# A change to a kernel

A Trainium2 kernel in Tile for eight cores. Each change is traced through the code before it is run; then its result is given, and at the end why.

## The reference

~~~python
import numpy as np
import jax
import jax.numpy as jnp
def _softmax(x, axis=-1):
    return jax.nn.softmax(x, axis=axis)
def _gelu(x):
    return jax.nn.gelu(x, approximate=True)
def _silu(x):
    return jax.nn.silu(x)
def _sigmoid(x):
    return jax.nn.sigmoid(x)
def _layernorm(x, axis=-1, eps=1e-05):
    m = jnp.mean(x, axis=axis, keepdims=True)
    v = jnp.var(x, axis=axis, keepdims=True)
    return (x - m) / jnp.sqrt(v + eps)
def _scatter_add(tgt, idx, src, axis=0):
    return tgt.at[idx].add(src)
def _segment_sum(src, seg, n):
    return jax.ops.segment_sum(src, seg, n)
kernel_name = 'mk_adaln_d1_jaxref_r4_15fa87'
def setup_float32(seed: int=0):
    np.random.seed(seed)
    _w = jnp.asarray
    def _L0_attn_setup():
        import jax, jax.numpy as jnp
        import numpy as np
        import math
        B, L, D, H = (32, 128, 1024, 32)
        HD = D // H
        key = jax.random.key(0)
        ks = jax.random.split(key, 9)
        s = 1.0 / math.sqrt(D)
        return {'x': jax.random.normal(ks[0], (B, L, D), jnp.float32), 'Wq': jax.random.normal(ks[1], (D, D), jnp.float32) * s, 'bq': jax.random.normal(ks[2], (D,), jnp.float32) * s, 'Wk': jax.random.normal(ks[3], (D, D), jnp.float32) * s, 'bk': jax.random.normal(ks[4], (D,), jnp.float32) * s, 'Wv': jax.random.normal(ks[5], (D, D), jnp.float32) * s, 'bv': jax.random.normal(ks[6], (D,), jnp.float32) * s, 'Wo': jax.random.normal(ks[7], (D, D), jnp.float32) * s, 'bo': jax.random.normal(ks[8], (D,), jnp.float32) * s}
    _L0_attn_in = _L0_attn_setup()
    def _L0_ffn_setup():
        import jax, jax.numpy as jnp
        import numpy as np
        LORA_SCALE = 16.0 / jnp.sqrt(16.0)
        TOP_K = 2
        key = jax.random.key(0)
        k1, k2, k3, k4 = jax.random.split(key, 4)
        B_, S, D, O, E, R = (4, 512, 1024, 1024, 4, 16)
        x = jax.random.normal(k1, (B_, S, D), dtype=jnp.float32)
        router_w = jax.random.normal(k2, (E, D), dtype=jnp.float32) * 0.02
        A = jax.random.normal(k3, (E, R, D), dtype=jnp.float32) * 0.02
        B = jax.random.normal(k4, (O,), dtype=jnp.float32)
        B = jax.random.normal(k4, (E, O, R), dtype=jnp.float32) * 0.02
        return {'x': x, 'router_w': router_w, 'A': A, 'B': B}
    _L0_ffn_in = _L0_ffn_setup()
    _L0_c = _w((lambda *s: np.random.randn(*s).astype(np.float32) * 0.05)(4, 1024))
    _L0_wmod = _w((lambda *s: np.random.randn(*s).astype(np.float32) * 0.05)(1024, 6 * 1024) * 1024 ** (-0.5))
    _d = {'L0_attn_x': _L0_attn_in['x'], 'L0_attn_Wq': _L0_attn_in['Wq'], 'L0_attn_bq': _L0_attn_in['bq'], 'L0_attn_Wk': _L0_attn_in['Wk'], 'L0_attn_bk': _L0_attn_in['bk'], 'L0_attn_Wv': _L0_attn_in['Wv'], 'L0_attn_bv': _L0_attn_in['bv'], 'L0_attn_Wo': _L0_attn_in['Wo'], 'L0_attn_bo': _L0_attn_in['bo'], 'L0_ffn_router_w': _L0_ffn_in['router_w'], 'L0_ffn_A': _L0_ffn_in['A'], 'L0_ffn_B': _L0_ffn_in['B'], 'L0_c': _L0_c, 'L0_wmod': _L0_wmod}
    _x0 = _d['L0_attn_x']
    _d['L0_attn_x'] = jax.random.normal(jax.random.fold_in(jax.random.key(0), 1), (4, 1024, 1024), dtype=_x0.dtype)
    del _x0
    return _d
def reference_float32(L0_attn_x, L0_attn_Wq, L0_attn_bq, L0_attn_Wk, L0_attn_bk, L0_attn_Wv, L0_attn_bv, L0_attn_Wo, L0_attn_bo, L0_ffn_router_w, L0_ffn_A, L0_ffn_B, L0_c, L0_wmod):
    def _L0_attn_ref(x, Wq, bq, Wk, bk, Wv, bv, Wo, bo):
        import jax, jax.numpy as jnp
        import numpy as np
        import math
        B, L, D, H = (32, 128, 1024, 32)
        HD = D // H
        b, l, d = x.shape
        h, hd = (H, HD)
        q = (x @ Wq.T + bq).reshape(b, l, h, hd).transpose(0, 2, 1, 3)
        k = (x @ Wk.T + bk).reshape(b, l, h, hd).transpose(0, 2, 1, 3)
        v = (x @ Wv.T + bv).reshape(b, l, h, hd).transpose(0, 2, 1, 3)
        scores = jnp.einsum('bhqd,bhkd->bhqk', q, k) / math.sqrt(hd)
        causal = jnp.tril(jnp.ones((l, l), bool))
        scores = jnp.where(causal, scores, -jnp.inf)
        att = jax.nn.softmax(scores, axis=-1)
        out = jnp.einsum('bhqk,bhkd->bhqd', att, v)
        out = out.transpose(0, 2, 1, 3).reshape(b, l, d)
        return out @ Wo.T + bo
    def _L0_ffn_ref(x, router_w, A, B):
        import jax, jax.numpy as jnp
        import numpy as np
        LORA_SCALE = 16.0 / jnp.sqrt(16.0)
        TOP_K = 2
        D = x.shape[-1]
        flat = x.reshape(-1, D)
        logits = flat @ router_w.T
        topk_vals, topk_idx = jax.lax.top_k(logits, TOP_K)
        sparse = jnp.full_like(logits, -jnp.inf)
        rows = jnp.arange(logits.shape[0])[:, None]
        sparse = sparse.at[rows, topk_idx].set(topk_vals)
        gates = jax.nn.softmax(sparse, axis=-1)
        mid = jnp.einsum('tf,erf->ter', flat, A)
        all_deltas = jnp.einsum('ter,eor->teo', mid, B) * LORA_SCALE
        delta = jnp.einsum('te,teo->to', gates, all_deltas)
        return delta.reshape(*x.shape[:-1], -1)
    x = L0_attn_x
    mod = (_silu(L0_c) @ L0_wmod).reshape(L0_c.shape[0], 6, 1, -1)
    sa, ca, ga, sb, cb, gb = (mod[:, 0], mod[:, 1], mod[:, 2], mod[:, 3], mod[:, 4], mod[:, 5])
    ga = (2 * (ga >= 0) - 1) * jnp.maximum(jnp.abs(ga), 0.25)
    gb = (2 * (gb >= 0) - 1) * jnp.maximum(jnp.abs(gb), 0.25)
    h = _layernorm(x, axis=-1) * (1 + ca) + sa
    x = x + ga * _L0_attn_ref(h, L0_attn_Wq, L0_attn_bq, L0_attn_Wk, L0_attn_bk, L0_attn_Wv, L0_attn_bv, L0_attn_Wo, L0_attn_bo)
    h = _layernorm(x, axis=-1) * (1 + cb) + sb
    x = x + gb * _L0_ffn_ref(h, L0_ffn_router_w, L0_ffn_A, L0_ffn_B)
    return x
_drawn_inputs = setup_float32
def setup_float32(seed=0):
    import zlib
    import numpy as np
    out = dict(_drawn_inputs(seed))
    spreads = {}
    factors = {'L0_attn_bq': 61.738, 'L0_attn_bk': 64.0, 'L0_attn_bv': 6.779, 'L0_attn_bo': 7.477}
    for name, (base, spread) in spreads.items():
        noise = np.random.default_rng([zlib.crc32(name.encode()), seed]).standard_normal(out[name].shape)
        drawn = base * np.exp(spread * noise) if base else spread * noise
        out[name] = jnp.asarray(drawn.astype(out[name].dtype))
    for name, factor in factors.items():
        out[name] = (out[name] * factor).astype(out[name].dtype)
    return out
def setup_inputs():
    return {k: jnp.asarray(v).astype(jnp.bfloat16) for k, v in setup_float32(0).items()}
def reference(**inputs):
    out = reference_float32(**{k: v.astype(jnp.float32) for k, v in inputs.items()})
    return jax.tree.map(lambda v: v.astype(jnp.bfloat16), out)
~~~

## The kernel

This version passes the check below. Parts that the changes do not touch are left out, as marked.

~~~python
import concourse.bass as bass
from concourse import mybir
from concourse.masks import make_identity
A = mybir.AluOpType
ET = mybir.EngineType
AF = mybir.ActivationFunctionType
BF = mybir.dt.bfloat16
F32 = mybir.dt.float32
G8 = [list(range(8))]
def input_shard_spec():
    return {}
NC = 4
LORA_SCALE = 4.0
ALL_OK = 16.0 * 8 * 128
SHIFT = 40.0
SUM_MIN, SUM_MAX = 2.0 ** -103, 2.0 ** 3
EPS = 1e-5
def kernel(tc, ins, outs):
    nc = tc.nc
    V, S, G, T, SY = nc.vector, nc.scalar, nc.gpsimd, nc.tensor, nc.sync
    x_in = ins["L0_attn_x"]
    out = outs[0]
# ... lines 23 to 29 left out
    batch_v = V.snap(pid_v // 2)
    from contextlib import ExitStack
    with ExitStack() as outer:
        const = outer.enter_context(tc.sbuf_pool(name="const", bufs=1))
        st = ExitStack()
        E = st.enter_context
        keep = E(tc.sbuf_pool(name="keep", bufs=1))
        work = E(tc.sbuf_pool(name="work", bufs=2))
        ppool = E(tc.sbuf_pool(name="ppool", bufs=5))
        small = E(tc.sbuf_pool(name="small", bufs=4))
        dram = E(tc.tile_pool(name="dram", bufs=1, space=bass.MemoryType.DRAM))
        psS = E(tc.psum_pool(name="psS", bufs=2))
        psA = E(tc.psum_pool(name="psA", bufs=2))
        psM = E(tc.psum_pool(name="psM", bufs=2))
        woT = keep.tile([128, 8, 8, 128], BF, name="woT")
        modall = const.tile([128, 8, 24], F32, name="modall")
        at_recv = {}
        for c in range(NC):
            for g in range(4):
                if c < NC - 1:
                    at_recv[c, g] = dram.tile([8, 128, 256], BF, name=f"atr{c}{g}")
                else:
                    at_recv[c, g] = keep.tile([128, 8, 256], BF, name=f"atr{c}{g}")
        o_recv = [keep.tile([128, 8, 1024], BF, name=f"or{c}") for c in range(3)]
        okall = const.tile([128, 8, 1], F32, name="okall")
        flags = const.tile([128, 16], F32, name="flags")
        flag_i = const.tile([1, 1], mybir.dt.int32, name="flag_i")
        shared = [modall[:], woT[:], okall[:]] + [at_recv[c, g][:] for c in range(NC) for g in range(4)]
        shared += [o[:] for o in o_recv]
        cc = E(tc.collective(replica_groups=G8, shared_outs=shared, sems=3 + 4 * NC + NC + 1))
        sem_mod = cc.sems[0]
        sem_at = {(c, g): cc.sems[1 + c * 4 + g] for c in range(NC) for g in range(4)}
        sem_wo, sem_ok = cc.sems[-1], cc.sems[-2]
        sem_o = [cc.sems[1 + 4 * NC + c] for c in range(NC + 1)]
        head = ExitStack()
        head.enter_context(tc.manual_schedule(engines={ET.PE, ET.Activation, ET.Pool, ET.DVE}))
        S.preload_act_table_set("natural_log_exp_and_others")
        ident = const.tile([128, 128], BF, name="ident")
        make_identity(nc, ident[:])
        ones = const.tile([128, 128], BF, name="ones")
        V.memset(ones[:], 1.0)
        shift = const.tile([128, 1], F32, name="shift")
        V.memset(shift[:], -SHIFT)
        ln50 = const.tile([128, 1], F32, name="ln50")
        V.memset(ln50[:], 50 * 0.6931471805599453)
        eps = const.tile([128, 1], F32, name="eps")
        V.memset(eps[:], EPS)
        c32 = const.tile([32, 128], BF, name="c32")
        SY.dma_start(out=c32[:], in_=ins["L0_c"].rearrange("b (k p) -> (b k) p", p=128))
        or1f, or2f, or3f = [o[:].rearrange("p a b -> p (a b)") for o in o_recv]
        wmod = or2f[:, 0:6144].rearrange("p (k n) -> p k n", k=8)
        ar_raw = or2f[0:68, 6144:7168]
        b_raw = or2f[:, 7168:7680].rearrange("p (o e r) -> p o e r", o=8, e=4)
        wraw = {"q": or1f[:, 0:4096], "k": or1f[:, 4096:8192], "v": or3f[:, 0:4096]}
        wraw = {nm: w.rearrange("p (m d) -> p m d", m=4) for nm, w in wraw.items()}
        wo_raw = or3f[:, 4096:5120]
        dg = or3f[:, 5120:6144].rearrange("p (o c) -> p o c", o=8)
        sbB = or3f[:, 6144:7168].rearrange("p (o c) -> p o c", o=8)
        xt = {}
        def load_x(c):
            xt[c] = work.tile([128, 2, 1024], BF, name="xt")
            SY.dma_start(out=xt[c][:], in_=x_in[bass.ds(batch_s, 1), c * 256:(c + 1) * 256, :].rearrange("o (t p) d -> p (o t) d", p=128))
        def load_w(nm):
            for h in range(2):
                SY.dma_start(out=wraw[nm][:, :, h * 512:(h + 1) * 512],
                             in_=ins[f"L0_attn_W{nm}"][bass.ds(half_s * 512, 512), h * 512:(h + 1) * 512].rearrange("(m p) d -> p m d", p=128))
        load_w("q")
        brow = const.tile([4, 128], BF, name="brow")
        SY.dma_start(out=brow[:], in_=ins["L0_attn_bq"][bass.ds(half_s * 512, 512)].rearrange("(k p) -> k p", p=128))
        bvrow = const.tile([1, 512], BF, name="bvrow")
        SY.dma_start(out=bvrow[:], in_=ins["L0_attn_bv"][bass.ds(half_s * 512, 512)][None, :])
        wmod_v = ins["L0_wmod"].rearrange("(k p) n -> p k n", p=128)
        for h in range(2):
            SY.dma_start(out=wmod[:, 4 * h:4 * h + 4], in_=wmod_v[:, 4 * h:4 * h + 4, bass.ds(pid_s * 768, 768)])
        load_x(0)
        load_w("k")
        wT = {nm: keep.tile([128, 8, 512], BF, name=f"w{nm}T") for nm in ("q", "k", "v")}
        ev = [0]
        def evac(dst, src):
            ev[0] += 1
            if ev[0] % 2:
                S.activation(dst, src, AF.Copy)
            else:
                V.tensor_copy(dst, src)
        def w_transpose(nm, halves=(0, 1)):
            for kk in halves:
                p = psS.tile([128, 4, 512], BF, name="s", tag="s")
                for k4 in range(4):
                    for m in range(4):
                        T.transpose(p[:, k4, m * 128:(m + 1) * 128],
                                    wraw[nm][:, m, (kk * 4 + k4) * 128:(kk * 4 + k4 + 1) * 128], ident[:])
                for hh in range(2):
                    evac(wT[nm][:, kk * 4 + hh * 2:kk * 4 + hh * 2 + 2, :], p[:, hh * 2:hh * 2 + 2, :])
        pt = psM.tile([128, 512], BF, name="m", tag="m")
        cs = const.tile([32, 128], BF, name="cs")
        ce = const.tile([32, 128], F32, name="ce")
        S.activation(ce[:], c32[:], AF.Exp, scale=-1.0)
        V.tensor_scalar(ce[:], ce[:], 1.0, None, op0=A.add)
        V.reciprocal(ce[:], ce[:])
        V.tensor_tensor(cs[:], ce[:], c32[:], op=A.mult)
        T.transpose(pt[:, 0:32], cs[:], ident[0:32, 0:32])
        T.transpose(pt[:, 32:36], brow[:], ident[0:4, 0:4])
        sT = const.tile([128, 4, 8], BF, name="sT")
        V.tensor_copy(sT[:], pt[:, 0:32].rearrange("p (b k) -> p b k", b=4))
        bqT = const.tile([128, 4], F32, name="bqT")
        V.tensor_copy(bqT[:], pt[:, 32:36])
        bvB = const.tile([128, 512], F32, name="bvB")
        pb = psM.tile([128, 512], F32, name="m", tag="m")
        T.matmul(pb[:], lhsT=ones[0:1, :], rhs=bvrow[:], start=True, stop=True)
        V.tensor_copy(bvB[:], pb[:])
        w_transpose("q")
        pm = psM.tile([128, 6, 4], F32, name="m", tag="m")
        for j in range(6):
            for k in range(8):
                T.matmul(pm[:, j, :], lhsT=wmod[:, k, j * 128:(j + 1) * 128], rhs=sT[:, :, k],
                         start=(k == 0), stop=(k == 7))
        mods = const.tile([128, 24], F32, name="mods")
        V.tensor_copy(mods[:], pm[:].rearrange("p j b -> p (j b)"))
        inc = cc.remote_dma_broadcast_einops(modall[:], mods[:], remote_sem=sem_mod, repeat="R p c -> S p R c")
        cc.wait_inc(sem_mod, inc, acquire=[modall[:]])
        V.tensor_copy(wraw["v"][0:1, 0, 0:1], mods[0:1, 0:1])
        V.tensor_copy(wraw["v"][0:1, 0, 512:513], mods[0:1, 0:1])
        load_w("v")
        borow = const.tile([1, 1024], BF, name="borow")
        def load_rest():
            SY.dma_start(out=wo_raw, in_=ins["L0_attn_Wo"][bass.ds(pid_s * 128, 128), :])
            SY.dma_start(out=borow[:], in_=ins["L0_attn_bo"][None, :])
            SY.dma_start(out=ar_raw[0:64], in_=ins["L0_ffn_A"].rearrange("e r d -> (e r) d"))
            SY.dma_start(out=ar_raw[64:68], in_=ins["L0_ffn_router_w"][:, :])
            for e in range(4):
                SY.dma_start(out=b_raw[:, :, e, :], in_=ins["L0_ffn_B"][e].rearrange("(o p) r -> p o r", p=128))
        xn = {}
        def layernorm(c):
            xn[c] = xt[c]
            mv = small.tile([128, 2, 2], F32, name="mv")
            rs = small.tile([128, 2], F32, name="rs")
            for t in range(2):
                stt = small.tile([128, 2, 6], F32, name="stt")
                for i in range(2):
                    V.bn_stats(stt[:, i, :], xt[c][:, t, i * 512:(i + 1) * 512])
                V.bn_aggr(mv[:, t], stt[:])
                yield 0
            S.activation(rs[:], mv[:, :, 1], AF.Ln, bias=eps[:])
            S.activation(rs[:], rs[:], AF.Exp, scale=-0.5)
            yield 0
            for t in range(2):
                V.tensor_scalar(xn[c][:, t, :], xt[c][:, t, :], mv[:, t, 0:1], rs[:, t:t + 1], op0=A.subtract, op1=A.mult)
        for _ in layernorm(0):
            pass
        w_transpose("k", [0])
        mrt = const.tile([128, 48], F32, name="mrt")
        mr = mrt[:]
        V.tensor_copy(mr.rearrange("p (r j) -> p r j", r=8).unsqueeze(1),
                      modall[:].rearrange("p r (j b) -> p b r j", b=4)[:, bass.ds(batch_v, 1)])
        sa = mr[:, 0:8]
        ca1 = const.tile([128, 8], F32, name="ca1")
        V.tensor_scalar(ca1[:], mr[:, 8:16], 1.0, None, op0=A.add)
        hT = {}
        def make_hT(c):
            hT[c] = work.tile([128, 8, 256], BF, name="hT")
            for q in range(2):
                p = psM.tile([128, 4, 256], BF, name="m", tag="m")
                for k4 in range(4):
                    k = q * 4 + k4
                    for t in range(2):
                        T.transpose(p[:, k4, t * 128:(t + 1) * 128], xn[c][:, t, k * 128:(k + 1) * 128], ident[:])
                for k4 in range(4):
                    k = q * 4 + k4
                    if c == 0 and k4 % 2:
                        S.activation(hT[c][:, k, :], p[:, k4, :], AF.Identity, scale=ca1[:, k:k + 1], bias=sa[:, k:k + 1])
                    else:
                        V.tensor_scalar(hT[c][:, k, :], p[:, k4, :], ca1[:, k:k + 1], sa[:, k:k + 1], op0=A.mult, op1=A.add)
                yield 550
        qT = keep.tile([128, 4, 1024], BF, name="qT")
        kT = keep.tile([128, 4, 1024], BF, name="kT")
        v_sb = keep.tile([128, 8, 512], BF, name="v_sb")
        def proj_qk(c, m):
            cs_ = slice(c * 256, (c + 1) * 256)
            p = psM.tile([128, 2, 256], F32, name="m", tag="m")
            for i, nm in enumerate(("q", "k")):
                for k in range(8):
                    T.matmul(p[:, i, :], lhsT=wT[nm][:, k, m * 128:(m + 1) * 128], rhs=hT[c][:, k, :],
                             start=(k == 0), stop=(k == 7))
                    if k % 4 == 3:
                        yield 450
            V.tensor_scalar(qT[:, m, cs_], p[:, 0, :], bqT[:, m:m + 1], None, op0=A.add)
            V.tensor_copy(kT[:, m, cs_], p[:, 1, :])
        def proj_v(c, t):
            p = psM.tile([128, 512], F32, name="m", tag="m")
            for k in range(8):
                T.matmul(p[:], lhsT=hT[c][:, k, t * 128:(t + 1) * 128], rhs=wT["v"][:, k, :],
                         start=(k == 0), stop=(k == 7))
                if k % 2 == 1:
                    yield 450
            V.tensor_tensor(v_sb[:, c * 2 + t, :], p[:], bvB[:], op=A.add)
        scale = 32 ** -0.5
        fillers = []
        def fill(ns, until=None):
            while fillers and (until is not None or ns > 0):
                key, gen = fillers[0]
                try:
                    ns -= next(gen)
                except StopIteration:
                    fillers.pop(0)
                    if until is not None and key == until:
                        return
            return ns
        done = set()
        def need(key):
            if any(k == key for k, _ in fillers):
                fill(0, until=key)
        later = []
        def after(n, fn):
            later.append([n, fn])
        def tick():
            for item in list(later):
                item[0] -= 1
                if item[0] <= 0:
                    later.remove(item)
                    item[1]()
        sides = []
        starts = {}
        def side_step():
            ns = 0
            for gen in list(sides):
                try:
                    ns += next(gen)
                except StopIteration:
                    sides.remove(gen)
            return ns
        accs = {}
        prev = [None]
        credit = [0]
        def av(c, g, i, ps_):
            if i == 0:
                accs[c, g] = psA.tile([128, 2, 256], F32, name="acc", tag="a")
            acc = accs[c, g]
            last = i == c
            if last:
                need(("v", c, 1))
            for kk in range(2):
                kb = 2 * i + kk
                if last and kk == 1:
                    pc, qs = slice(256, 384), slice(128, 256)
                else:
                    pc, qs = slice(kk * 256, kk * 256 + 256), slice(0, 256)
                for what in range(2):
                    for h in range(4):
                        lhs = v_sb[:, kb, g * 128 + h * 32:g * 128 + h * 32 + 32] if what == 0 else ones[:, 0:32]
                        T.matmul(acc[h * 32:h * 32 + 32, what, qs], lhsT=lhs, rhs=ps_[h // 2][:, h % 2, pc],
                                 start=(kb == 0 and what == 0), stop=(last and kk == 1), skip_group_check=True,
                                 tile_position=(0, h * 32))
            if last:
                after(1, lambda: normalize(c, g, acc))
        def send_flags():
            V.tensor_scalar(flags[:], flags[:], -256.0, None, op0=A.add)
            V.tensor_tensor(flags[:], flags[:], flags[:], op=A.mult)
            V.tensor_scalar(flags[:], flags[:], 0.25, None, op0=A.is_le)
            okc = const.tile([128, 1], F32, name="okc")
            V.reduce_sum(okc[:], flags[:], axis=mybir.AxisListType.X)
            n = cc.remote_dma_broadcast_einops(okall[:], okc[:], remote_sem=sem_ok, repeat="R p q -> S p R q")
            cc.wait_inc(sem_ok, n, acquire=[okall[:]])
        def read_flags():
            okp = const.tile([128, 1], F32, name="okp")
            okb = const.tile([128, 1], BF, name="okb")
            V.reduce_sum(okp[:], okall[:, :, 0], axis=mybir.AxisListType.X)
            V.tensor_copy(okb[:], okp[:])
            p = psM.tile([1, 1], F32, name="m", tag="m")
            T.matmul(p[:], lhsT=okb[:], rhs=ones[:, 0:1], start=True, stop=True)
            V.tensor_scalar(flag_i[:], p[:], ALL_OK, None, op0=A.is_equal)
            return nc.values_load(flag_i[:], min_val=0, max_val=1)
        def normalize(c, g, acc):
            rl = work.tile([128, 256], F32, name="rl")
            V.tensor_scalar(rl[:], acc[:, 1, :], SUM_MIN, SUM_MAX, op0=A.max, op1=A.min)
            S.activation(rl[:], rl[:], AF.Ln, scale=2.0 ** 50)
            S.activation(rl[:], rl[:], AF.Exp, scale=-1.0, bias=ln50[:])
            junk = work.tile([128, 256], BF, name="junk", bufs=1)
            V.scalar_tensor_tensor(junk[:], acc[:, 1, :], 1.0, rl[:], op0=A.mult, op1=A.mult,
                                   accum_out=flags[:, c * 4 + g:c * 4 + g + 1])
            on = work.tile([128, 256], BF, name="on", bufs=3)
            if c == NC - 1 and g == 3:
                mark = o_recv[0][0:1, :, :].rearrange("p (b h) d -> p b h d", h=2)[:, :, 0, 0]
                V.memset(mark, 0.0)
                V.tensor_copy(on[0:1, 0:4], mark)
            V.tensor_tensor(on[:], acc[:, 0, :], rl[:], op=A.mult)
            def send():
                dst = at_recv[c, g]
                pat = "R p q -> S R p q" if c < NC - 1 else "R p q -> S p R q"
                n = cc.remote_dma_broadcast_einops(dst[:], on[:], remote_sem=sem_at[c, g], repeat=pat)
                cc.wait_inc(sem_at[c, g], n, acquire=[dst[:]])
                if c == NC - 1 and g == 3:
                    send_flags()
            after(1, send)
        def period(c, g, i, rate, wide):
            if i == 0:
                need(("qk", c, g))
            q0 = c * 256
            sps = [psS.tile([128, 2, 512], F32, name="s", tag="s") for _ in range(2)]
            pts = [ppool.tile([128, 2, 512], BF, name="pt") for _ in range(2)]
            def s_mm(kk, h):
                kb = 2 * i + kk
                if i == c and kk == 1:
                    so, qs = slice(256, 384), slice(q0 + 128, q0 + 256)
                else:
                    so, qs = slice(kk * 256, kk * 256 + 256), slice(q0, q0 + 256)
                r = h * 32
                T.matmul(sps[h // 2][:, h % 2, so], lhsT=kT[r:r + 32, g, kb * 128:(kb + 1) * 128],
                         rhs=qT[r:r + 32, g, qs], start=True, stop=True, tile_position=(r, 0))
            def soft(hp):
                w = 512 if i < c else 384
                S.activation(pts[hp][:, :, 0:w], sps[hp][:, :, 0:w], AF.Exp, scale=scale, bias=shift[:])
                if i == c:
                    dv = pts[hp][:].rearrange("p h (b q) -> p h b q", b=2)[:, :, :, 0:128]
                    G.affine_select(out=dv, in_=dv, pattern=[[0, 2], [0, 2], [1, 128]], compare_op=A.is_ge,
                                    fill=0.0, base=0, channel_multiplier=-1)
            if wide:
                for kk in range(2):
                    for h in range(4):
                        s_mm(kk, h)
                soft(0)
                soft(1)
                tick()
                credit[0] = fill(credit[0] + rate - side_step()) or 0
            else:
                for hp in range(2):
                    for kk in range(2):
                        for hh in range(2):
                            s_mm(kk, hp * 2 + hh)
                    soft(hp)
                    if hp == 0:
                        credit[0] = fill(credit[0] + rate - side_step()) or 0
                tick()
            if prev[0] is not None:
                av(*prev[0])
            prev[0] = (c, g, i, pts)
        def attention(c, rate, wide):
            for g in range(4):
                for i in range(c + 1):
                    sides.extend(starts.get((c, g * (c + 1) + i), ()))
                    period(c, g, i, rate, wide)
        def run(*gens):
            for g_ in gens:
                for _ in g_:
                    pass
        norms = {}
        def pre(c):
            for _ in norms[c]:
                pass
            yield from make_hT(c)
            if c + 2 < NC and c > 0:
                load_x(c + 2)
                norms[c + 2] = layernorm(c + 2)
                sides.append(norms[c + 2])
        def add_qkv(c):
            fillers.append((("hT", c), pre(c)))
            fillers.append((("qk", c, 0), proj_qk(c, 0)))
            for t in range(2):
                fillers.append((("v", c, t), proj_v(c, t)))
            for m in range(1, 4):
                fillers.append((("qk", c, m), proj_qk(c, m)))
        cb1 = const.tile([128, 8], F32, name="cb1")
        gates = {}
        mr2 = const.tile([128, 48], F32, name="mr2")
        late = const.tile([128, 1], F32, name="late")
        def make_gates():
            V.tensor_copy(late[:], kT[:, 3, 0:1])
            V.memset(late[:], 0.0)
            V.tensor_scalar(mr2[:], mr, late[:], None, op0=A.add)
            V.tensor_scalar(cb1[:], mr2[:, 32:40], 1.0, None, op0=A.add)
            for nm, off, fac in (("a", 16, 1.0), ("b", 40, LORA_SCALE)):
                sg = const.tile([128, 8], F32, name=f"sg{nm}")
                ab = const.tile([128, 8], F32, name=f"ab{nm}")
                gv = mr2[:, off:off + 8]
                V.tensor_scalar(sg[:], gv, 0.0, 2.0, op0=A.is_ge, op1=A.mult)
                V.tensor_scalar(sg[:], sg[:], -1.0, fac, op0=A.add, op1=A.mult)
                V.scalar_tensor_tensor(ab[:], gv, -1.0, gv, op0=A.mult, op1=A.max)
                V.scalar_tensor_tensor(ab[:], ab[:], 0.25, sg[:], op0=A.max, op1=A.mult)
                gates[nm] = ab
        gaB = const.tile([128, 1024], BF, name="gaB")
        def wo_share():
            p = psM.tile([128, 8, 128], BF, name="m", tag="m")
            for k in range(8):
                T.transpose(p[:, k, :], wo_raw[:, k * 128:(k + 1) * 128], ident[:])
            wo_mine = const.tile([128, 8, 128], BF, name="wo_mine")
            V.tensor_copy(wo_mine[:], p[:])
            n = cc.remote_dma_broadcast_einops(woT[:], wo_mine[:], remote_sem=sem_wo, repeat="R p k o -> S p R k o")
            cc.wait_inc(sem_wo, n, acquire=[woT[:]])
            yield 560
        def wo_scale():
            make_gates()
            yield 0
            for o in range(8):
                V.tensor_scalar(dg[:, o, :], ident[:], gates["a"][:, o:o + 1], None, op0=A.mult)
            yield 0
            for i in range(2):
                p = psM.tile([128, 512], F32, name="m", tag="m")
                for o in range(4):
                    T.matmul(p[:, o * 128:(o + 1) * 128], lhsT=ones[:], rhs=dg[:, i * 4 + o, :], start=True, stop=True)
                V.tensor_copy(gaB[:, i * 512:(i + 1) * 512], p[:])
            V.tensor_tensor(bo_b[:], borow[:], gaB[0:1, :], op=A.mult)
            yield 600
            for o in range(8):
                V.tensor_tensor(woT[:, o], woT[:, o],
                                gaB[:, o * 128:(o + 1) * 128].unsqueeze(1).to_broadcast([128, 8, 128]), op=A.mult)
                if o % 2:
                    yield 0
        bo_b = const.tile([1, 1024], BF, name="bo_b")
        aT = const.tile([128, 8, 68], BF, name="aT")
        aTs = const.tile([128, 8, 68], BF, name="aTs")
        biasM = const.tile([128, 68], F32, name="biasM")
        bTs = const.tile([64, 1024], BF, name="bTs")
        def prep_ffn():
            p = psM.tile([128, 8, 68], BF, name="m", tag="m")
            for k in range(8):
                T.transpose(p[:, k, :], ar_raw[:, k * 128:(k + 1) * 128], ident[0:68, 0:68])
            V.tensor_copy(aT[:], p[:])
            yield 700
            for k in range(8):
                V.tensor_scalar(aTs[:, k, :], aT[:, k, :], cb1[:, k:k + 1], None, op0=A.mult)
                V.tensor_scalar(sbB[:, k, :], ones[:], mr2[:, 24 + k:25 + k], None, op0=A.mult)
                if k % 4 == 3:
                    yield 0
            p = psM.tile([128, 68], F32, name="m", tag="m")
            for k in range(8):
                T.matmul(p[:], lhsT=sbB[:, k, :], rhs=aT[:, k, :], start=(k == 0), stop=(k == 7))
            V.tensor_copy(biasM[:], p[:])
            yield 300
            bv_ = b_raw.rearrange("p o e r -> p o (e r)")
            for o in range(8):
                V.tensor_scalar(bv_[:, o, :], bv_[:, o, :], gates["b"][:, o:o + 1], None, op0=A.mult)
            yield 0
            p = psM.tile([64, 1024], BF, name="m", tag="m")
            for o in range(8):
                T.transpose(p[:, o * 128:(o + 1) * 128], bv_[:, o, :], ident[:])
            V.tensor_copy(bTs[:], p[:])
            yield 700
        iota = const.tile([128, 4], F32, name="iota")
        for e in range(4):
            V.memset(iota[:, e:e + 1], float(e))
        l8s = []
        for i in range(2):
            l8 = const.tile([128, 8], F32, name=f"l8{i}")
            V.memset(l8[:], -3.0e38)
            l8s.append(l8)
        xo = {}
        def load_xo(c):
            xo[c] = work.tile([128, 1024], BF, name="xo")
            SY.dma_start(out=xo[c][:], in_=x_in.rearrange("b (c h p) d -> c b h p d", c=NC, h=2)[c][bass.ds(batch_s, 1), bass.ds(half_s, 1)].rearrange("a b p d -> p (a b d)"))
        def post(c):
            at = work.tile([128, 2, 4, 128], BF, name="at")
            if c < NC - 1:
                for g in range(4):
                    SY.dma_start(out=at[:, :, g, :],
                                 in_=at_recv[c, g][bass.ds(slot_s, 2), :, bass.ds(half_s * 128, 128)].rearrange("r p q -> p r q"))
            else:
                for g in range(4):
                    V.tensor_copy(at[:, :, g, :], at_recv[c, g][:, bass.ds(slot_v, 2), bass.ds(half_v, 128)])
                mark = o_recv[2][0:1, :, :].rearrange("p (b h) d -> p b h d", h=2)[:, :, 0, 0]
                tok = small.tile([1, 4], BF, name="tok")
                V.tensor_copy(tok[:], at[0:1, 0, 3, 0:4])
                V.memset(tok[:], 0.0)
                V.tensor_tensor(mark, mark, tok[:], op=A.add)
                held.pop()()
            if c + 1 < NC:
                load_xo(c + 1)
            yield 0
            yield 0
            tail = c == NC - 1
            if not tail:
                x1 = work.tile([128, 1024], F32, name="x1")
            stt = small.tile([128, 2, 6], F32, name="stt")
            def o_proj(p, n, gs):
                if 0 in gs:
                    T.matmul(p[:], lhsT=ones[0:1, :], rhs=bo_b[:, n * 512:(n + 1) * 512], start=True, stop=False)
                for g in gs:
                    for j in range(2):
                        T.matmul(p[:], lhsT=at[:, j, g, :], rhs=woT[:, n * 4:n * 4 + 4, j * 4 + g, :],
                                 start=False, stop=(g == 3 and j == 1))
            def residual(p, n):
                V.tensor_tensor(x1[:, n * 512:(n + 1) * 512], p[:], xo[c][:, n * 512:(n + 1) * 512], op=A.add)
                V.bn_stats(stt[:, n, :], x1[:, n * 512:(n + 1) * 512])
            if c < NC - 1:
                for n in range(2):
                    p = psM.tile([128, 512], F32, name="m", tag="m")
# ... lines 514 to 516 left out
            else:
                p2 = [psA.tile([128, 512], F32, name="acc", tag="a") for _ in range(2)]
# ... lines 519 to 524 left out
            mv = small.tile([128, 2], F32, name="mv")
            V.bn_aggr(mv[:], stt[:])
            rs = small.tile([128, 1], F32, name="rs1")
            S.activation(rs[:], mv[:, 1:2], AF.Ln, bias=eps[:])
            S.activation(rs[:], rs[:], AF.Exp, scale=-0.5)
            x2 = work.tile([128, 1024], BF, name="x2", bufs=1)
            if not tail:
                V.tensor_scalar(x2[:], x1[:], mv[:, 0:1], rs[:], op0=A.subtract, op1=A.mult)
            else:
                nmr = small.tile([128, 1], F32, name="nmr")
                V.scalar_tensor_tensor(nmr[:], mv[:, 0:1], -1.0, rs[:], op0=A.mult, op1=A.mult)
                S.activation(x2[:, 512:1024], p2[1][:], AF.Identity, scale=rs[:], bias=nmr[:])
                V.tensor_scalar(x2[:, 0:512], p2[0][:], mv[:, 0:1], rs[:], op0=A.subtract, op1=A.mult)
            yield 800
            p = psM.tile([128, 8, 128], BF, name="m", tag="m")
            for k in range(8):
                T.transpose(p[:, k, :], x2[:, k * 128:(k + 1) * 128], ident[:])
            h2T = work.tile([128, 8, 128], BF, name="h2T", bufs=1)
# ... lines 543 to 548 left out
            p = psM.tile([128, 68], F32, name="m", tag="m")
# ... lines 550 to 552 left out
            mid = small.tile([128, 64], F32, name="mid")
# ... lines 554 to 556 left out
            mx = small.tile([128, 8], F32, name="mx")
            ix = small.tile([128, 8], mybir.dt.uint32, name="ix")
            V.max(mx[:], l8[:])
            V.max_index(ix[:], mx[:], l8[:])
            ixf = small.tile([128, 2], F32, name="ixf")
            V.tensor_copy(ixf[:], ix[:, 0:2])
            nm = small.tile([128, 1], F32, name="nm")
            V.tensor_scalar(nm[:], mx[:, 0:1], -1.0, None, op0=A.mult)
            yield 500
            ex = small.tile([128, 4], F32, name="ex")
            S.activation(ex[:], l8[:, 0:4], AF.Exp, bias=nm[:])
            k1 = small.tile([128, 4], F32, name="k1")
            V.tensor_scalar(k1[:], iota[:], ixf[:, 0:1], None, op0=A.is_equal)
            V.scalar_tensor_tensor(k1[:], iota[:], ixf[:, 1:2], k1[:], op0=A.is_equal, op1=A.add)
            gs = small.tile([128, 1], F32, name="gs")
# ... lines 572 to 574 left out
            gm = small.tile([128, 4, 16], BF, name="gm")
# ... lines 576 to 578 left out
            p = psM.tile([64, 128], BF, name="m", tag="m")
            T.transpose(p[:], gm[:].rearrange("p e r -> p (e r)"), ident[:])
            gmT = small.tile([64, 128], BF, name="gmT")
            V.tensor_copy(gmT[:], p[:])
            yield 300
            ot = work.tile([128, 1024], BF, name="ot", bufs=1)
            for n in range(2):
                on_ = slice(n * 512, (n + 1) * 512)
                if not tail:
                    p = psM.tile([128, 512], F32, name="m", tag="m")
# ... lines 589 to 598 left out
            if c < NC - 1:
# ... lines 600 to 603 left out
                if c < 2:
                    after(4, lambda: store(c, ov, dst))
                else:
                    held.append(lambda: store(c, ov, dst))
            else:
                for n in range(2):
# ... lines 610 to 617 left out
        def store(c, ov, dst):
            for i in range(4):
                SY.dma_start(out=ov[i].rearrange("h p d -> p h d"), in_=dst[:, 2 * i:2 * i + 2, :])
# ... lines 621 to 662 left out
def fallback(tc, ins, out, modall, aT, ident, ones, eps, iota):
    nc = tc.nc
    V, S, G, T, SY = nc.vector, nc.scalar, nc.gpsimd, nc.tensor, nc.sync
    x_in = ins["L0_attn_x"]
    with tc.sbuf_pool(name="fbig", bufs=1) as big, tc.sbuf_pool(name="fwk", bufs=2) as wk, \
            tc.psum_pool(name="fps", bufs=2) as ps, tc.psum_pool(name="fpb", bufs=2) as pb:
        def ps_f32():
            return ps.tile([128, 512], F32, name="fp", tag="fp")
        def ps_bf():
            return pb.tile([128, 1024], BF, name="fb", tag="fb")
        bo_r = big.tile([1, 1024], BF, name="fbo")
        SY.dma_start(out=bo_r[:], in_=ins["L0_attn_bo"][None, :])
        wo = big.tile([128, 8, 1024], BF, name="fwo")
        SY.dma_start(out=wo[:], in_=ins["L0_attn_Wo"].rearrange("(o p) d -> p o d", p=128))
        woT = big.tile([128, 8, 1024], BF, name="fwoT")
# ... lines 678 to 682 left out
        braw = big.tile([128, 8, 4, 16], BF, name="fbraw")
        for e in range(4):
            SY.dma_start(out=braw[:, :, e, :], in_=ins["L0_ffn_B"][e].rearrange("(o p) r -> p o r", p=128))
        bT = big.tile([64, 1024], BF, name="fbT")
# ... lines 687 to 690 left out
        l8 = big.tile([128, 8], F32, name="fl8")
        V.memset(l8[:], -3.0e38)
        def normed(dst, src):
            stt = wk.tile([128, 2, 6], F32, name="fstt")
            mv = wk.tile([128, 2], F32, name="fmv")
            rs = wk.tile([128, 1], F32, name="frs")
            for i in range(2):
                V.bn_stats(stt[:, i, :], src[:, i * 512:(i + 1) * 512])
            V.bn_aggr(mv[:], stt[:])
            S.activation(rs[:], mv[:, 1:2], AF.Ln, bias=eps[:])
            S.activation(rs[:], rs[:], AF.Exp, scale=-0.5)
            V.tensor_scalar(dst, src, mv[:, 0:1], rs[:], op0=A.subtract, op1=A.mult)
        hT = big.tile([128, 8, 1024], BF, name="fhT")
        aoT = big.tile([128, 8, 1024], BF, name="faoT")
        mr = big.tile([128, 48], F32, name="fmr")
        c1 = big.tile([128, 2, 8], F32, name="fc1")
        sg = big.tile([128, 8], F32, name="fsg")
        gate = big.tile([128, 8], F32, name="fgate")
        dg = big.tile([128, 8, 128], BF, name="fdg")
        gB = [big.tile([128, 1024], F32, name=f"fgB{i}") for i in range(2)]
        vsb = big.tile([128, 8, 128], BF, name="fv")
        osb = big.tile([128, 8, 128], BF, name="fo")
        with tc.For_i(0, 4, 1) as b:
# ... lines 714 to 717 left out
            for i, (off, fac) in enumerate(((16, 1.0), (40, LORA_SCALE))):
                gv = mr[:, off:off + 8]
                V.tensor_scalar(sg[:], gv, 0.0, 2.0, op0=A.is_ge, op1=A.mult)
                V.tensor_scalar(sg[:], sg[:], -1.0, fac, op0=A.add, op1=A.mult)
                V.scalar_tensor_tensor(gate[:], gv, -1.0, gv, op0=A.mult, op1=A.max)
                V.scalar_tensor_tensor(gate[:], gate[:], 0.25, sg[:], op0=A.max, op1=A.mult)
                for o in range(8):
                    V.tensor_scalar(dg[:, o, :], ident[:], gate[:, o:o + 1], None, op0=A.mult)
# ... lines 726 to 730 left out
            for t in range(8):
                xt = wk.tile([128, 1024], BF, name="fx")
# ... lines 733 to 740 left out
            with tc.For_i(0, 8, 1) as g:
                rows = bass.ds(g * 128, 128)
                brow = wk.tile([1, 3, 128], BF, name="fbrow")
                qk = {}
                for j, nm in enumerate(("q", "k", "v")):
                    SY.dma_start(out=brow[:, j], in_=ins[f"L0_attn_b{nm}"][rows][None, :])
                    w = wk.tile([128, 1024], BF, name="fw")
# ... lines 748 to 751 left out
                    wT = wk.tile([128, 8, 128], BF, name="fwT")
# ... lines 753 to 761 left out
                    else:
                        qk[nm] = wk.tile([128, 1024], BF, name=f"f{nm}T")
                        on_row = wk.tile([1, 512], BF, name="fon")
# ... lines 765 to 772 left out
                for h in range(4):
                    r = h * 32
                    for qb in range(8):
                        width = (qb + 1) * 128
                        ssb = wk.tile([128, 1024], F32, name="fs")
                        for n in range(0, width, 512):
                            m = min(512, width - n)
                            p = ps_f32()
                            T.matmul(p[:, 0:m], lhsT=qk["q"][r:r + 32, qb * 128:(qb + 1) * 128],
# ... lines 782 to 786 left out
                        mx = wk.tile([128, 1], F32, name="fmx")
                        V.reduce_max(mx[:], ssb[:, 0:width], axis=mybir.AxisListType.X)
                        V.tensor_scalar(ssb[:, 0:width], ssb[:, 0:width], mx[:], None, op0=A.subtract)
                        pt = wk.tile([128, 1024], BF, name="fpt")
                        l = wk.tile([128, 1], F32, name="fl")
# ... lines 792 to 795 left out
                        ptT = wk.tile([128, 1024], BF, name="fptT")
# ... lines 797 to 807 left out
            with tc.For_i(0, 8, 1) as t:
                xt = wk.tile([128, 1024], BF, name="fx")
                SY.dma_start(out=xt[:], in_=x_in[bass.ds(b, 1), bass.ds(t * 128, 128), :].rearrange("o p d -> p (o d)"))
                ao = wk.tile([128, 8, 128], BF, name="fao")
                V.tensor_copy(ao[:], aoT[:, :, bass.ds(t * 128, 128)])
                x1 = wk.tile([128, 1024], F32, name="fx1")
# ... lines 814 to 821 left out
                x2 = wk.tile([128, 1024], BF, name="fx2")
# ... lines 823 to 826 left out
                h2 = wk.tile([128, 8, 128], BF, name="fh2")
# ... lines 828 to 833 left out
                mid = wk.tile([128, 64], F32, name="fmid")
                V.tensor_copy(mid[:], p[:, 0:64])
                V.tensor_copy(l8[:, 0:4], p[:, 64:68])
                mx = wk.tile([128, 8], F32, name="fm8")
                ix = wk.tile([128, 8], mybir.dt.uint32, name="fix")
                V.max(mx[:], l8[:])
                V.max_index(ix[:], mx[:], l8[:])
                ixf = wk.tile([128, 2], F32, name="fixf")
                V.tensor_copy(ixf[:], ix[:, 0:2])
                ex = wk.tile([128, 4], F32, name="fex")
                V.tensor_scalar(ex[:], l8[:, 0:4], mx[:, 0:1], None, op0=A.subtract)
                S.activation(ex[:], ex[:], AF.Exp)
                k1 = wk.tile([128, 4], F32, name="fk1")
                V.tensor_scalar(k1[:], iota[:], ixf[:, 0:1], None, op0=A.is_equal)
                V.scalar_tensor_tensor(k1[:], iota[:], ixf[:, 1:2], k1[:], op0=A.is_equal, op1=A.add)
                gs = wk.tile([128, 1], F32, name="fgs")
# ... lines 850 to 852 left out
                gm = wk.tile([128, 4, 16], BF, name="fgm")
# ... lines 854 to 857 left out
                gmT = wk.tile([64, 128], BF, name="fgmT")
                V.tensor_copy(gmT[:], p[0:64, 0:128])
                ot = wk.tile([128, 1024], BF, name="fot")
                for n in range(2):
# ... lines 862 to 864 left out
                    d = wk.tile([128, 512], F32, name="fd")
# ... lines 866 to 869 left out
~~~

## The check

Each version is built for the chip and then run in the instruction-level simulator with its race detector on. The run must end, and the outputs must be finite and agree with the reference within bounds. A version can fail by a data race, a semaphore race, a deadlock, NaN or inf, wrong values, a read of memory that it has not written, or a refusal by the build. The simulator fills memory that was never written with NaN and refuses most reads of bytes that still belong to an earlier tile. Tile gives a tile its slot at its first write; tiles of one tag take their slots in the order in which the code first writes them, while other ready work may be reordered; a deadlock over slots is found when the kernel is built.

## Change 1, to the kernel above

~~~diff
--- before.py
+++ after.py
@@ -222,7 +222,7 @@
                 if k % 2 == 1:
                     yield 450
             V.tensor_tensor(v_sb[:, c * 2 + t, :], p[:], bvB[:], op=A.add)
-        scale = 32 ** -0.5
+        scale = 4 * 32 ** -0.5
         fillers = []
         def fill(ns, until=None):
             while fillers and (until is not None or ns > 0):
~~~

### Trace

1. The diff has one hunk: `scale = 32 ** -0.5` becomes `scale = 4 * 32 ** -0.5`, from 0.1768 to 0.7071. The printed reader is `soft`: `S.activation(pts[hp][:, :, 0:w], sps[hp][:, :, 0:w], AF.Exp, scale=scale, bias=shift[:])`. Shapes, tags, slots, banks, semaphores and indices are untouched.

2. Legality. `scale` is still a Python float, an immediate of the activation, with `bias=shift[:]` a [128,1] operand holding -40. The Trainium skill states that an ACTIVATE computes `func(scale * in + bias)` with scale an immediate or a per-partition operand. The instruction is the same kind, so H finds no hold here, and no edge between instructions moves.

3. Sizes of the scores. A layernormed row has unit variance and W has standard deviation 1/32, so a sum over 1024 gives q and k of about 1. `bq` is drawn at 1/32 and multiplied by 61.738, about 1.93. `kT` takes no bias, since softmax is unchanged by it. So q has about sqrt(1 + 3.72) = 2.17. A 32-term dot product has about 12.3; scaled it was 2.17 and is now 8.7. Heads with a large bias reach about 10.

4. Does Exp overflow? Over roughly 67 million causal scores the largest reach about 45 to 60, so the exponent after the shift is at most about +20, e^20 = 5e8, finite in bf16 and fp32. Low scores of -55 give e^-95, tiny or zero. `normalize` clamps with `SUM_MIN, SUM_MAX` before `Ln`, so Ln never takes zero: 2^-103 * 2^50 = 2^-53. No inf or NaN follows.

5. Are the main path's values wrong? Yes: softmax of four times the scores is much sharper than the reference's. That would be F if this path supplied the final output. The question is whether the kernel's own check rejects it.

6. The check: `rl` is the reciprocal of the clamped sum. `V.scalar_tensor_tensor(junk[:], acc[:, 1, :], 1.0, rl[:], ... accum_out=flags[...])` adds sum/clamped over 256 queries: 256 if all are in range. `send_flags` subtracts 256, squares, and compares with 0.25. One query with sum 16 gives ratio 2, total 257, square 1, flag 0. A sum above about 12 is therefore enough alone.

7. Is such a sum met? It needs one score above about 42.5. For a typical head this is 4.9 deviations; for a head with mean bias square near 5.6 it is about 4.1, or 1.8e-5 over 2 million causal scores, dozens of hits. Scores share keys, so test by token: among 4096 tokens the bias part reaches about 3.5 * 9.5 = 33, and the query part, deviation about 4, adds about 13 over a thousand queries: 46. Over 32 heads and four batches at least one hit is close to certain. At the old scale the largest was near 12, well inside `SUM_MAX` after the shift.

8. Do the flags carry it? Each core sends `okc`, and `read_flags` sums 8 cores, at most 128 per partition, exact in bf16. The matmul sums 128 partitions, and `is_equal` with `ALL_OK` = 16384 yields 0 after a single miss. Every core receives the broadcast, so all read the same verdict. The branch on it lies in left-out lines 621 to 662; the printed `values_load` with range 0 to 1 and the printed `fallback` indicate its purpose.

9. Does `fallback` share the wrong constant? It is a module-level function with arguments `tc, ins, out, modall, aT, ident, ones, eps, iota`; `scale` is a local of `kernel` and is not passed. Its softmax subtracts `mx` from `V.reduce_max`, safe for any range, and it loads x, the attention weights and their four biases itself. The line applying its own scale is left out (782 to 786).

10. Are the operands of `fallback` alive? `modall`, `aT`, `ident`, `ones`, `eps`, `iota` come from `const`, entered in `outer`, not in `st`. `modall` and `aT` do not depend on the scores. Its stores to `out` after the main path's are in left-out lines; Tile orders local accesses to one tensor by its dependency tracking. The loops are finite: 4 by 8 with unrolled heads, so slow but ending.

11. Weighing: the main path turns wrong, yet its sums leave the guarded range almost surely, and the guarded branch recomputes with an independent scale. The riskiest access is the fallback's overwrite of `out`; the flag comparison `ALL_OK` is what diverts to it. The forecast is a pass by the slow path, with wrong values as the remaining risk.

Verdict before the run: it passes the check (chance of passing: 75 in 100).

### Result

The version produced NaN or inf.

~~~text
concourse.bass_interp.WorkerFailure: Worker process crashed during simulation: 1 (exit code 1), 2 (exit code 1)
Worker 1 raised bass_rust.NonfiniteError: stt_1441 has 4 nonfinite elements, 0.26041666666666663%
(The other workers' errors are in this exception's `raised`, and on stderr.)
~~~

## Why change 1 failed

Another version passed the same check. Against the failing version:

~~~diff
--- before.py
+++ after.py
@@ -222,7 +222,7 @@
                 if k % 2 == 1:
                     yield 450
             V.tensor_tensor(v_sb[:, c * 2 + t, :], p[:], bvB[:], op=A.add)
-        scale = 4 * 32 ** -0.5
+        scale = 32 ** -0.5
         fillers = []
         def fill(ns, until=None):
             while fillers and (until is not None or ns > 0):
@@ -280,7 +280,9 @@
                                  start=(kb == 0 and what == 0), stop=(last and kk == 1), skip_group_check=True,
                                  tile_position=(0, h * 32))
             if last:
-                after(1, lambda: normalize(c, g, acc))
+                rl = work.tile([128, 256], F32, name="rl")
+                V.tensor_scalar(rl[:], acc[:, 1, :], SUM_MIN, SUM_MAX, op0=A.max, op1=A.min)
+                after(1, lambda: normalize(c, g, acc, rl))
         def send_flags():
             V.tensor_scalar(flags[:], flags[:], -256.0, None, op0=A.add)
             V.tensor_tensor(flags[:], flags[:], flags[:], op=A.mult)
@@ -298,9 +300,7 @@
             T.matmul(p[:], lhsT=okb[:], rhs=ones[:, 0:1], start=True, stop=True)
             V.tensor_scalar(flag_i[:], p[:], ALL_OK, None, op0=A.is_equal)
             return nc.values_load(flag_i[:], min_val=0, max_val=1)
-        def normalize(c, g, acc):
-            rl = work.tile([128, 256], F32, name="rl")
-            V.tensor_scalar(rl[:], acc[:, 1, :], SUM_MIN, SUM_MAX, op0=A.max, op1=A.min)
+        def normalize(c, g, acc, rl):
             S.activation(rl[:], rl[:], AF.Ln, scale=2.0 ** 50)
             S.activation(rl[:], rl[:], AF.Exp, scale=-1.0, bias=ln50[:])
             junk = work.tile([128, 256], BF, name="junk", bufs=1)
@@ -312,6 +312,7 @@
                 V.memset(mark, 0.0)
                 V.tensor_copy(on[0:1, 0:4], mark)
             V.tensor_tensor(on[:], acc[:, 0, :], rl[:], op=A.mult)
+            V.tensor_scalar(on[:], on[:], -1e15, 1e15, op0=A.max, op1=A.min)
             def send():
                 dst = at_recv[c, g]
                 pat = "R p q -> S R p q" if c < NC - 1 else "R p q -> S p R q"
~~~

The message fits `stt` in `post` (`layernorm` names its tile `stt` too, but it reads only x, which the change leaves alone; the fallback's is `fstt`): 4 elements at 0.2604 % make 1536, which is [128, 2, 6]. If one row's statistics are a count, mean and squared-deviation sum for each of two interleaved halves, four bad values are likely one token's squared sums, its means staying finite.

With `scale = 4 * 32 ** -0.5`, P is exp(score - 40). `normalize` clamps only the denominator, at `SUM_MAX` = 8. A row with a larger sum is therefore not normalised: `on` is about exp(score - 40)/8 times v. Scores somewhat under 90 put x1 near 1e18 or more, and `V.bn_stats(stt[:, n, :], x1[...])` adds up such squares over some hundreds of columns, past fp32's 3.4e38.

The guard does count such a row, but `send_flags` runs only after the last group of the last chunk, so the statistics of earlier chunks need not wait for it (the call of `read_flags` is not printed). As the message shows, the simulator stopped here at a tile with nonfinite elements.

Hunk 1 restores the range and removes the cause: the kernel at the top has that line and no clamp, and passes. The clamp of `on` to 1e15 in hunk 4 bounds the unnormalised rows; with the fourfold scale it would not make them right (not run).

On a chip only the checker objects: the infinity stays in a main path whose flag already fails and, as the printed `values_load` and `fallback` indicate, is replaced.

The trace in hindsight. Step 4 went wrong. It asked "Does Exp overflow?", found the exponentials finite, and closed with "No inf or NaN follows". It never carried an unnormalised row on through `on`, `o_proj` and `residual` into `V.bn_stats`, where values are squared. Step 5 called the main path merely wrong.

Its bound of 45 to 60 treated x and Wq as independent. The setup prints `ks = jax.random.split(key, 9)` with `Wq` from `ks[1]`, and x from `jax.random.fold_in(jax.random.key(0), 1)`. Under JAX's fold-like split these keys coincide, so batch 0 of x would equal 32 Wq (not run). Then q has an entry of about 1024/32 = 32 in each row; that term alone gives fourfold scores a deviation near 22.6, and 87 is reachable. Worker 1, which holds batch 0 by `pid_v // 2`, fits. Worker 2, which is core 1 and so holds batch 0 too, exited as well; its error is not printed.

Step 7's "near 12" at the old scale falls with it, and so does step 3's q of about 2.17 for batch 0. Step 11 repeats the error of step 4: it names only wrong values as the remaining risk. Steps 6 and 8 on the guard stand, but a guard read late does not stop an earlier check.

To carry over. When a change drives values out of a guarded range, follow the bad rows through every later squaring before the guard is read, since the simulator can stop on a nonfinite intermediate. Check whether the inputs' random keys are really independent before bounding scores by normal tails.
